# Reordering the Vector engine's residue work for the layer-2 and layer-0 weights inside the per-sample loop

A Trainium2 kernel in raw Bass, reviewed for correctness before it was run.

## The reference

~~~python
import numpy as np
import jax
import jax.numpy as jnp
def _softmax(x, axis=-1):
    return jax.nn.softmax(x, axis=axis)
def _gelu(x):
    return jax.nn.gelu(x, approximate=True)
def _silu(x):
    return jax.nn.silu(x)
def _sigmoid(x):
    return jax.nn.sigmoid(x)
def _layernorm(x, axis=-1, eps=1e-05):
    m = jnp.mean(x, axis=axis, keepdims=True)
    v = jnp.var(x, axis=axis, keepdims=True)
    return (x - m) / jnp.sqrt(v + eps)
def _scatter_add(tgt, idx, src, axis=0):
    return tgt.at[idx].add(src)
def _segment_sum(src, seg, n):
    return jax.ops.segment_sum(src, seg, n)
kernel_name = 'mk_cond_resid_d4_seqx_r2_0e01d8'
def setup_inputs(seed: int=0):
    np.random.seed(seed)
    _w = jnp.asarray
    def _rec_inputs():
        import jax
        import jax.numpy as jnp
        _rk = jax.random.key(seed)
        x = -0.0003929 + 0.9999 * jax.random.normal(jax.random.fold_in(_rk, 1), (128, 128, 512), jnp.float32)
        _lenS = 128 - jax.random.randint(jax.random.fold_in(_rk, 7), (128,), 0, max(1, 128 // 4) + 1, jnp.int32)
        _lenS2 = 128 - jax.random.randint(jax.random.fold_in(_rk, 8), (128,), 0, max(1, 128 // 4) + 1, jnp.int32)
        itok_B_0_7 = jax.random.randint(jax.random.fold_in(_rk, 11), (128,), 0, 8, jnp.int32)
        condB_deltat = jax.random.uniform(jax.random.fold_in(_rk, 12), (128,), jnp.float32, 0.0, 1.99976)
        itok_B_0_63 = jax.random.randint(jax.random.fold_in(_rk, 13), (128,), 0, 64, jnp.int32)
        itok_B_0_8 = jax.random.randint(jax.random.fold_in(_rk, 14), (128,), 0, 9, jnp.int32)
        return (x, itok_B_0_7, condB_deltat, itok_B_0_63, itok_B_0_8)
    x, itok_B_0_7, condB_deltat, itok_B_0_63, itok_B_0_8 = _rec_inputs()
    def _L0_cond_setup():
        import jax, jax.numpy as jnp
        import numpy as np
        S, O, H = (8, 512, 512)
        B, N = (32, 256)
        key = jax.random.key(seed)
        k1, k2, k3, k4 = jax.random.split(key, 4)
        x = jax.random.normal(k1, (B, N, H), dtype=jnp.float32)
        subject_id = jax.random.randint(k2, (B,), 0, S)
        wbound = jnp.sqrt(2.0 / 6.0) * jnp.sqrt(3.0 / H)
        weight = jax.random.uniform(k3, (S, O, H), minval=-wbound, maxval=wbound, dtype=jnp.float32)
        bbound = 1.0 / jnp.sqrt(H)
        bias = jax.random.uniform(k4, (S, O), minval=-bbound, maxval=bbound, dtype=jnp.float32)
        return {'x': x, 'subject_id': subject_id, 'weight': weight, 'bias': bias}
    _L0_cond_all = _L0_cond_setup()
    _L0_cond_in = {k: v for k, v in _L0_cond_all.items() if k in ('weight', 'bias')}
    del _L0_cond_all
    def _L1_cond_setup():
        import jax, jax.numpy as jnp
        import numpy as np
        B, F, T = (128, 64, 512)
        key = jax.random.key(seed)
        k1, k2, k3, k4 = jax.random.split(key, 4)
        x = jax.random.normal(k1, (B, 2 * F, T), dtype=jnp.float32)
        delta_t = jax.random.uniform(k2, (B,), dtype=jnp.float32, minval=0.5, maxval=2.0)
        amplitudes = jax.random.uniform(k3, (F,), dtype=jnp.float32, minval=0.7, maxval=1.3)
        frequencies = jax.random.uniform(k4, (F,), dtype=jnp.float32, minval=0.0, maxval=2.0 * np.pi)
        return {'x': x, 'delta_t': delta_t, 'amplitudes': amplitudes, 'frequencies': frequencies}
    _L1_cond_all = _L1_cond_setup()
    _L1_cond_in = {k: v for k, v in _L1_cond_all.items() if k in ('amplitudes', 'frequencies')}
    del _L1_cond_all
    def _L2_cond_setup():
        import jax, jax.numpy as jnp
        import numpy as np
        NUM_CATEGORIES = 64
        INPUT_DIM = 512
        HIDDEN_DIM = 512
        B = 128
        S = 64
        key = jax.random.key(seed)
        kx, kc, kw = jax.random.split(key, 3)
        x = jax.random.normal(kx, (B, S, INPUT_DIM), dtype=jnp.float32)
        cat_ids = jax.random.randint(kc, (B,), 0, NUM_CATEGORIES, dtype=jnp.int32)
        W = 0.02 * jax.random.normal(kw, (NUM_CATEGORIES, INPUT_DIM, HIDDEN_DIM), dtype=jnp.float32)
        b = jnp.zeros((NUM_CATEGORIES, HIDDEN_DIM), dtype=jnp.float32)
        return {'x': x, 'cat_ids': cat_ids, 'W': W, 'b': b}
    _L2_cond_all = _L2_cond_setup()
    _L2_cond_in = {k: v for k, v in _L2_cond_all.items() if k in ('W', 'b')}
    del _L2_cond_all
    def _L3_cond_setup():
        import jax, jax.numpy as jnp
        import numpy as np
        LN_EPS = 1e-05
        key = jax.random.key(seed)
        ks = jax.random.split(key, 8)
        B, S, H, A, L = (32, 1024, 512, 128, 10)
        return {'hidden_states': jax.random.normal(ks[0], (B, S, H), dtype=jnp.float32), 'language_ids': jax.random.randint(ks[1], (B,), 0, L, dtype=jnp.int64), 'W1': jax.random.normal(ks[2], (L, H, A), dtype=jnp.float32) * (1.0 / np.sqrt(H)), 'b1': jnp.zeros((L, A), dtype=jnp.float32), 'W2': jax.random.normal(ks[3], (L, A, H), dtype=jnp.float32) * (1.0 / np.sqrt(A)), 'b2': jnp.zeros((L, H), dtype=jnp.float32), 'gamma': jnp.ones((L, H), dtype=jnp.float32), 'beta': jnp.zeros((L, H), dtype=jnp.float32)}
    _L3_cond_all = _L3_cond_setup()
    _L3_cond_in = {k: v for k, v in _L3_cond_all.items() if k in ('W1', 'b1', 'W2', 'b2', 'gamma', 'beta')}
    del _L3_cond_all
    return {'x': x, 'itok_B_0_7': itok_B_0_7, 'condB_deltat': condB_deltat, 'itok_B_0_63': itok_B_0_63, 'itok_B_0_8': itok_B_0_8, 'L0_cond_weight': _L0_cond_in['weight'], 'L0_cond_bias': _L0_cond_in['bias'], 'L1_cond_amplitudes': _L1_cond_in['amplitudes'], 'L1_cond_frequencies': _L1_cond_in['frequencies'], 'L2_cond_W': _L2_cond_in['W'], 'L2_cond_b': _L2_cond_in['b'], 'L3_cond_W1': _L3_cond_in['W1'], 'L3_cond_b1': _L3_cond_in['b1'], 'L3_cond_W2': _L3_cond_in['W2'], 'L3_cond_b2': _L3_cond_in['b2'], 'L3_cond_gamma': _L3_cond_in['gamma'], 'L3_cond_beta': _L3_cond_in['beta']}
def reference(x, itok_B_0_7, condB_deltat, itok_B_0_63, itok_B_0_8, L0_cond_weight, L0_cond_bias, L1_cond_amplitudes, L1_cond_frequencies, L2_cond_W, L2_cond_b, L3_cond_W1, L3_cond_b1, L3_cond_W2, L3_cond_b2, L3_cond_gamma, L3_cond_beta):
    import jax
    import jax.numpy as jnp
    def _L0_cond_ref(x, subject_id, weight, bias):
        import jax, jax.numpy as jnp
        import numpy as np
        S, O, H = (8, 512, 512)
        B, N = (32, 256)
        W = weight[subject_id]
        b = bias[subject_id]
        y = jnp.einsum('bnh,boh->bno', x, W) + b[:, None, :]
        return y
    def _L1_cond_ref(x, delta_t, amplitudes, frequencies):
        import jax, jax.numpy as jnp
        import numpy as np
        B, F, T = (128, 64, 512)
        Bn = x.shape[0]
        Fn = amplitudes.shape[0]
        a = amplitudes[None, :] ** delta_t[:, None]
        ang = frequencies[None, :] * delta_t[:, None]
        c = a * jnp.cos(ang)
        s = a * jnp.sin(ang)
        xr = x.reshape(Bn, Fn, 2, -1)
        x0, x1 = (xr[:, :, 0], xr[:, :, 1])
        out0 = c[..., None] * x0 - s[..., None] * x1
        out1 = s[..., None] * x0 + c[..., None] * x1
        return jnp.stack([out0, out1], axis=2).reshape(x.shape)
    def _L2_cond_ref(x, cat_ids, W, b):
        import jax, jax.numpy as jnp
        import numpy as np
        NUM_CATEGORIES = 64
        INPUT_DIM = 512
        HIDDEN_DIM = 512
        B = 128
        S = 64
        selected_W = W[cat_ids]
        selected_b = b[cat_ids]
        out = jnp.einsum('bsd,bdh->bsh', x, selected_W) + selected_b[:, None, :]
        return out
    def _L3_cond_ref(hidden_states, language_ids, W1, b1, W2, b2, gamma, beta):
        import jax, jax.numpy as jnp
        import numpy as np
        LN_EPS = 1e-05
        w1 = W1[language_ids]
        w2 = W2[language_ids]
        h = jnp.einsum('bsh,bha->bsa', hidden_states, w1) + b1[language_ids][:, None, :]
        h = jax.nn.relu(h)
        adapted = jnp.einsum('bsa,bah->bsh', h, w2) + b2[language_ids][:, None, :]
        x = hidden_states + adapted
        mean = jnp.mean(x, axis=-1, keepdims=True)
        var = jnp.mean(jnp.square(x - mean), axis=-1, keepdims=True)
        normed = (x - mean) * jax.lax.rsqrt(var + LN_EPS)
        return normed * gamma[language_ids][:, None, :] + beta[language_ids][:, None, :]
    x = x + _L0_cond_ref(x, itok_B_0_7, L0_cond_weight, L0_cond_bias)
    x = x + _L1_cond_ref(x, condB_deltat, L1_cond_amplitudes, L1_cond_frequencies)
    x = x + _L2_cond_ref(x, itok_B_0_63, L2_cond_W, L2_cond_b)
    x = x + _L3_cond_ref(x, itok_B_0_8, L3_cond_W1, L3_cond_b1, L3_cond_W2, L3_cond_b2, L3_cond_gamma, L3_cond_beta)
    return x
_drawn_inputs = setup_inputs
def setup_inputs(seed=0):
    import zlib
    import numpy as np
    out = dict(_drawn_inputs(seed))
    spreads = {'L2_cond_b': (0.0, 0.1),
     'L3_cond_b1': (0.0, 0.331),
     'L3_cond_b2': (0.0, 0.1),
     'L3_cond_gamma': (1.0, 0.2),
     'L3_cond_beta': (0.0, 0.1)}
    factors = {}
    for name, (base, spread) in spreads.items():
        noise = np.random.default_rng([zlib.crc32(name.encode()), seed]).standard_normal(out[name].shape)
        drawn = base * np.exp(spread * noise) if base else spread * noise
        out[name] = jnp.asarray(drawn.astype(out[name].dtype))
    for name, factor in factors.items():
        out[name] = (out[name] * factor).astype(out[name].dtype)
    return out
~~~

## The kernel before

This version passed the check below.

Parts that the change does not touch are left out, as marked.

~~~python
import concourse.bass as bass
from concourse import mybir
from contextlib import ExitStack
fp32 = mybir.dt.float32
fp32r = mybir.dt.float32r
i32 = mybir.dt.int32
ALU = mybir.AluOpType
ACT = mybir.ActivationFunctionType
LN_EPS = 1e-5
PI = 3.14159265358979
PI_BELOW = 3.1415925
TWO_PI = (6.28125, 1.9350051879882812e-3, 3.0199159819388e-7)
ROUND = 12582912.0
def conditioned_residual_stack(
    nc: bass.Bass,
    xT: bass.AP,
    subject: bass.AP,
    category: bass.AP,
    language: bass.AP,
    delta_t: bass.AP,
    W0T: bass.AP,
    b0: bass.AP,
# ... lines 23 to 33 left out
):
    B, P, C, N = xT.shape
    S, D = b0.shape
    K = b2.shape[0]
    L, A = b1T.shape[1], b1T.shape[0]
    XB, WB, RB, X3B, OB = 4, 3, 4, 2, 3
    LAST = B - 1
    WD = C * D
    RAW, RAWB = 7, 5
    FIRST_ROUNDED = 3
    PERIOD, HEAD, TAIL = 12, 2, 6
    ctx = ExitStack()
    with ctx:
        def sb(name, shape, dt=fp32):
            return ctx.enter_context(nc.sbuf_tensor(name, shape, dt))
        def pb(name, shape):
            return ctx.enter_context(nc.psum_tensor(name, shape, fp32))
        def sem(name):
            return ctx.enter_context(nc.semaphore(name))
# ... lines 53 to 112 left out
        F = N // 2
# ... lines 114 to 122 left out
        E = B + 1
# ... lines 124 to 128 left out
        sample_rows = nc.dram_tensor("sample_rows", [B, 3 * D], fp32, kind="Internal").ap()
        id_rows = yb[0][0:1, 0:2 * B].bitcast(i32)
        token_row, ones_row = yb[0][0:1, 2 * B:2 * B + 2 * N], x3[0][0:1, 0:P]
        KL = K + L
# ... lines 133 to 632 left out
                if FIRST_ROUNDED <= s < FIRST_ROUNDED + len(wup_parts):
                    act.wait_ge(wup_loaded, 16)
                    round_wup(s - FIRST_ROUNDED)
                if s < LAST - 1:
                    round_x(s + 2)
                    round_w0(s + 2, first)
                if s < LAST:
                    round_w2(s + 1, 0)
                if s < LAST - 1:
                    make_diag(s + 2)
                copy_x3T(s, lang)
                if s < LAST:
                    round_x2T(s + 1)
                    round_w2(s + 1, 1)
            relu_h(LAST, lang)
            round_h(LAST)
            square(LAST - 1)
            square(LAST)
        @block.vector
        def _(dve):
            chain = [0]
            def link(ins):
                chain[0] += 1
                ins.then_inc(chained, 1)
                dve.wait_ge(chained, chain[0])
            def angles(part):
                if part == 0:
                    dve.wait_ge(token_values_made, 1)
                    dve.wait_ge(dt_loaded, 16)
                    link(dve.tensor_scalar(ang.rearrange("p (e n) -> p e n", e=2),
                                           freq_row[:, ::2].unsqueeze(1).broadcast_to([P, 2, F]), dt_col, None, ALU.mult))
                    link(dve.tensor_scalar(turns[:, 0:F], ang[:, 0:F], 0.5 / PI, 0.0, ALU.mult, ALU.add))
                    link(dve.tensor_scalar(turns[:, F:2 * F], ang[:, F:2 * F], 0.5 / PI, 0.25, ALU.mult, ALU.add))
                    link(dve.tensor_scalar(turns, turns, ROUND, None, ALU.add))
                    link(dve.tensor_scalar(turns, turns, ROUND, None, ALU.subtract))
                    return
                link(dve.scalar_tensor_tensor(out=angle, in0=turns, scalar=-TWO_PI[0], in1=ang,
                                              op0=ALU.mult, op1=ALU.add))
                for part in TWO_PI[1:]:
                    link(dve.scalar_tensor_tensor(out=angle, in0=turns, scalar=-part, in1=angle,
                                                  op0=ALU.mult, op1=ALU.add))
                link(dve.tensor_scalar(angle[:, F:2 * F], angle[:, F:2 * F], 0.5 * PI, None, ALU.add))
                dve.tensor_scalar(angle, angle, PI_BELOW, -PI_BELOW, ALU.min, ALU.max).then_inc(angles_reduced, 1)
            ranks = rank_row.rearrange("p (i e) -> p e i", e=2)
            dve.wait_ge(places_made, 4)
            dve.wait_ge(consts_made, 3)
            link(dve.tensor_copy(places, iplaces))
            link(dve.tensor_copy(row_places, iplaces[:, 0:B]))
            link(dve.tensor_copy(cols[:, 0:1], places[:, B:E]))
            link(dve.tensor_scalar(places[:, 1:2], places[:, 1:2], 4.0 * S * B, None, ALU.add))
            link(dve.scalar_tensor_tensor(out=places[:, B:E], in0=ident[:, 1:2], scalar=4.0 * S * B,
                                          in1=places[:, B:E], op0=ALU.mult, op1=ALU.add))
            link(dve.tensor_copy(ranks[:, 0], irank_row[:, 0:B // 2]))
            link(dve.tensor_copy(ranks[:, 1], irank_row[:, B // 2:B]))
            link(dve.tensor_scalar(far_places, rank_row, B / 2.0, None, ALU.is_ge))
            dve.wait_ge(subjects_loaded, 32)
            link(dve.tensor_copy(subjects, isubjects))
            link(dve.scalar_tensor_tensor(out=keys, in0=subjects, scalar=float(B), in1=places,
                                          op0=ALU.mult, op1=ALU.add))
            for n, scalar in ((0, -2.0 * S * B), (1, float(S * B))):
                link(dve.tensor_scalar(alike, subjects, subjects[:, n:n + 1], None, ALU.is_equal))
                link(dve.scalar_tensor_tensor(out=keys, in0=alike, scalar=scalar, in1=keys, op0=ALU.mult, op1=ALU.add))
            dve.wait_ge(weights_made, 1)
            link(dve.scalar_tensor_tensor(out=compared, in0=keys[:, 0:B], scalar=keys[:, B:E], in1=weights,
                                          op0=ALU.is_lt, op1=ALU.mult, accum_out=rank))
            dve.tensor_scalar(onehot, rank_row, rank, None, ALU.is_equal).then_inc(onehot_made, 1)
            link(dve.tensor_scalar(later, rank, -2.0, 2.0 * B - 1.0, ALU.mult, ALU.add))
            link(dve.scalar_tensor_tensor(out=position, in0=rank, scalar=2.0, in1=later, op0=ALU.mult, op1=ALU.min))
            link(dve.tensor_scalar(far, rank, B / 2.0, None, ALU.is_ge))
            link(dve.tensor_scalar(reached, row_places, position, None, ALU.is_ge))
            dve.scalar_tensor_tensor(out=reached, in0=far_places, scalar=far, in1=reached, op0=ALU.is_equal,
                                     op1=ALU.mult).then_inc(onehot_made, 1)
            dve.wait_ge(small_loaded, 16 * 2)
            dve.tensor_copy(cols[:, 2:4], icols[:, 2:4]).then_inc(onehot_made, 1)
            link(dve.tensor_copy(cols[:, 1:2], subjects[:, B:E]))
            link(dve.tensor_tensor(weights[:, 1:2], subjects[:, 0:1], subjects[:, 1:2], ALU.not_equal))
            link(dve.tensor_tensor(compared[:, 1:2], compared[:, 1:2], weights[:, 1:2], ALU.mult))
            link(dve.scalar_tensor_tensor(out=same, in0=subjects[:, 0:B], scalar=subjects[:, B:E], in1=weights,
                                          op0=ALU.is_equal, op1=ALU.mult, accum_out=total))
            link(dve.scalar_tensor_tensor(out=same, in0=subjects[:, 0:B], scalar=subjects[:, B:E], in1=compared,
                                          op0=ALU.is_equal, op1=ALU.mult, accum_out=earlier))
            link(dve.scalar_tensor_tensor(out=later, in0=earlier, scalar=-2.0, in1=total, op0=ALU.mult, op1=ALU.add))
            link(dve.scalar_tensor_tensor(out=earlier, in0=later, scalar=far, in1=earlier, op0=ALU.mult, op1=ALU.add))
            dve.tensor_scalar(cols[:, 4:5], earlier, far, None, ALU.is_le).then_inc(onehot_made, 1)
            dve.tensor_scalar(picked[:, 0:K], row_places[:, 0:K], cols[:, 2:3], None, ALU.is_equal).then_inc(picks_made, 1)
            dve.tensor_scalar(picked[:, K:KL], row_places[:, 0:L], cols[:, 3:4], None, ALU.is_equal).then_inc(picks_made, 1)
            dve.wait_ge(x_hi_made, 1)
            dve.tensor_tensor(x_lo[0][:, :], x_in[0][:, :], x_hi[0][:, :].bitcast(fp32), ALU.subtract)\
                .then_inc(x_lo_made, 1)
            def coefficients():
                dve.wait_ge(power_made, 4)
                dve.wait_ge(trig_made, 1)
                for n, wide in enumerate((sin_of, cos_of)):
                    dve.tensor_tensor(wide.rearrange("p (f e) -> p f e", e=2),
                                      power.unsqueeze(2).broadcast_to([P, F, 2]),
                                      trig[:, n * F:(n + 1) * F].unsqueeze(2).broadcast_to([P, F, 2]), ALU.mult)\
                        .then_inc(coef_wide, 1)
            def make_mix(s):
                if s >= 1:
                    dve.wait_ge(mix_done, s)
                if s == 0:
                    dve.wait_ge(pair_made, 2)
                dve.wait_ge(diag_made, s + 1)
                dve.scalar_tensor_tensor(out=mix[:, :], in0=signed_swap[:, :], scalar=sin1[:, s:s + 1],
                                         in1=ps_diag[:, 0:N], op0=ALU.mult, op1=ALU.add).then_inc(mix_made, 1)
            def rest_of_early_w0(s, n):
                half = halves[n]
                dve.wait_ge(w0_hi_made[n], s + 1)
                dve.tensor_tensor(w0_lo[s][:, half], w0_in[s][:, half], w0_hi[s][:, half].bitcast(fp32),
                                  ALU.subtract).then_inc(w0_lo_made[s], 1)
            def rest_of_w0(s, parts, first):
                e = s % 2
                with dve.If(first):
                    dve.wait_ge(w2_hi_made, 2 * s - 1)
                    dve.wait_ge(l0_done, s - 1)
                    for n in parts:
                        half = halves[n]
                        dve.tensor_tensor(w0_lo[e][:, half], w0_in[e][:, half], w0_hi[e][:, half].bitcast(fp32),
                                          ALU.subtract).then_inc(w0_lo_made[e], 1)
            def rest_of_w2(s, n):
                half = halves[n]
                if s >= 1:
                    dve.wait_ge(l2_done, s)
                dve.wait_ge(w2_hi_made, 2 * s + n + 1)
                dve.tensor_tensor(w2_lo[:, half], w2_in[s % WB][:, half], w2_hi[:, half].bitcast(fp32),
                                  ALU.subtract).then_inc(w2_lo_made, 1)
            def finish_l0(s):
                if s >= 1:
                    dve.wait_ge(mix_done, s)
                if s < 2:
                    dve.wait_ge(b0_loaded[s], 16)
                dve.wait_ge(l0_done, s + 1)
                dve.tensor_tensor(x1[:, :], ps_l0[:, :], b0_sb[s % 2][:, :], ALU.add).then_inc(x1_made, 1)
            def rest_of_x2T(s):
                if s >= 1:
                    dve.wait_ge(l2_done, s)
                dve.wait_ge(x2T_hi_made, s + 1)
                dve.tensor_tensor(x2T_lo[:, :], ps_mix[:, :], x2T_hi[:, :].bitcast(fp32), ALU.subtract)\
                    .then_inc(x2T_lo_made, 1)
            def finish_l2(s):
                dve.wait_ge(l2_done, s + 1)
                if s >= 2:
                    dve.wait_ge(x3beta_made, s - 1)
                if s < 2:
                    dve.tensor_copy(x3[s % X3B][:, :], ps_l2[:, :]).then_inc(x3_made, 1)
                    return
                dve.wait_ge(rows_loaded[s % RB], landed(s, RB))
                dve.tensor_tensor(x3[s % X3B][:, :], ps_l2[:, :], rows[s % RB][:, bias_of], ALU.add).then_inc(x3_made, 1)
            def rest_of_wup(n):
                dve.wait_ge(wup_hi_made, n + 1)
                dve.tensor_tensor(wup_lo[:, wup_parts[n]], wup_sb[:, wup_parts[n]],
                                  wup_hi[:, wup_parts[n]].bitcast(fp32), ALU.subtract).then_inc(wup_lo_made, 1)
            def add_x3(s):
                y = ps_y[s % 2]
                dve.wait_ge(up_done, s + 1)
                if s >= 1:
                    dve.wait_ge(mean_made, s)
                dve.scalar_tensor_tensor(out=y[:, :], in0=y[:, :], scalar=1.0, in1=x3[s % X3B][:, :],
                                         op0=ALU.mult, op1=ALU.add, accum_out=y_sum[:, :]).then_inc(y_made, 1)
            def centre(s):
                y = ps_y[s % 2]
                if s < 2:
                    dve.wait_ge(rows_loaded[s], 16)
                dve.wait_ge(squares_made, s + 1)
                dve.scalar_tensor_tensor(out=y[:, :], in0=y[:, :], scalar=neg_mean[:, 0:1],
                                         in1=rows[s % RB][:, gamma_of],
                                         op0=ALU.add, op1=ALU.mult).then_inc(scaled_made, 1)
            def finish_norm(s):
                if s >= OB:
                    dve.wait_ge(out_stored[s % OB], landed(s, OB) - 16)
                dve.wait_ge(x3beta_made, s + 1)
                dve.wait_ge(scaled_made, s + 1)
                dve.wait_ge(rstd_made, s + 1)
                dve.scalar_tensor_tensor(out=yb[s % OB][:, :], in0=ps_y[s % 2][:, :], scalar=rstd[:, 0:1],
                                         in1=x3_beta[s % 2][:, :], op0=ALU.mult, op1=ALU.add).then_inc(out_made, 1)
            rest_of_early_w0(0, 0)
            rest_of_early_w0(0, 1)
            make_mix(0)
            finish_l0(0)
            rest_of_w2(0, 0)
            rest_of_x2T(0)
            rest_of_w2(0, 1)
            make_mix(1)
            dve.wait_ge(tables_loaded, 16 * 4)
            dve.tensor_tensor(beta_in[K:KL, :], beta_in[K:KL, :], row_tables[K:KL, :], ALU.subtract)\
                .then_inc(beta_made, 1)
            finish_l2(0)
            rest_of_early_w0(1, 0)
            rest_of_early_w0(1, 1)
            angles(0)
            finish_l0(1)
            dve.wait_ge(ids_made, 3)
            first = is_first(dve, 2)
            def in_two_turns(s):
                return 18 <= s < 110
            for s in range(1, B):
                rest_of_w2(s, 0)
                rest_of_x2T(s)
                if FIRST_ROUNDED < s <= FIRST_ROUNDED + len(wup_parts):
                    rest_of_wup(s - FIRST_ROUNDED - 1)
                if s < LAST:
                    rest_of_w0(s + 1, (1,) if in_two_turns(s + 1) else (0, 1), first)
                rest_of_w2(s, 1)
                if s == 1:
                    angles(1)
                    finish_l2(1)
                    coefficients()
                    finish_l0(2)
                    dve.wait_ge(coef_sorted, 1)
                    dve.tensor_scalar(cos1[:, 2:B], ps_y[1][:, 2:B], 1.0, None, ALU.add).then_inc(coef_made, 1)
                    dve.wait_ge(coef_made, 2)
                if s < LAST:
                    make_mix(s + 1)
                first = is_first(dve, s + 2) if s < LAST - 1 else None
                if s >= 2:
                    centre(s - 2)
                if s >= 2:
                    finish_l2(s)
                    finish_norm(s - 2)
                    if s < LAST:
                        finish_l0(s + 1)
                if in_two_turns(s + 2):
                    rest_of_w0(s + 2, (0,), first)
                add_x3(s - 1)
            centre(LAST - 1)
            finish_norm(LAST - 1)
            add_x3(LAST)
            centre(LAST)
            finish_norm(LAST)
        @block.tensor
        def _(pe):
            def stay_busy(n):
                for _ in range(n):
                    pe.matmul(ps_mix[:, 0:N], ident[:, :], ident[:, :], start=True, stop=True)
            pe.wait_ge(consts_made, 3)
            stay_busy(6)
            pe.wait_ge(weights_made, 2)
            pe.wait_ge(token_row_loaded, 16 * 2)
            pe.matmul(ps_y[1][:, 0:2 * N], ones_row, token_row, start=True, stop=True).then_inc(token_values_spread, 1)
            stay_busy(10)
            pe.wait_ge(onehot_made, 4)
            for n in range(4):
                pe.matmul(ps_x3T[0:1, n * B:(n + 1) * B], cols[:, n:n + 1], onehot, start=True, stop=True)
            pe.matmul(ps_l2[0:1, 0:B], cols[:, 4:5], onehot, start=True, stop=True)
            pe.matmul(ps_l2[0:1, B:2 * B], cols[:, 4:5], reached, start=True, stop=True).then_inc(sorted_done, 1)
            def turn_picks():
                pe.wait_ge(picks_made, 2)
                pe.transpose(ps_y[0][0:KL, 0:B], picked[:, 0:KL], ident[:, :]).then_inc(picks_turned, 1)
            def turn_bup():
                pe.wait_ge(tables_loaded, 16 * 4)
                for c in range(C):
                    mm = pe.transpose(ps_hT[:, c * L:(c + 1) * L], row_tables[K:KL, c * P:(c + 1) * P],
                                      ident[K:KL, K:KL])
                mm.then_inc(bup_turned, 1)
            def gather_rows():
                pe.wait_ge(token_values_made, 1)
                pe.wait_ge(cat_made, 1)
                pe.matmul(ps_y[1][:, :], cat_onehot[0:KL, :], row_tables[0:KL, :], start=True, stop=True)\
                    .then_inc(rows_gathered, 1)
                pe.matmul(ps_y[0][:, :], cat_onehot[K:KL, :], gamma_in[K:KL, :], start=True, stop=True)\
                    .then_inc(rows_gathered, 1)
            def gather_beta():
                pe.wait_ge(beta_made, 1)
                pe.wait_ge(mix_made, 2)
                pe.matmul(ps_diag[:, :], cat_onehot[K:KL, :], beta_in[K:KL, :], start=True, stop=True)\
                    .then_inc(rows_gathered, 1)
            def sort_coefficients():
                pe.wait_ge(rows_copied, 3)
                pe.wait_ge(coef_wide, 2)
                pe.matmul(ps_y[0][:, 0:B], sin_of, onehot, start=True, stop=True)
                pe.matmul(ps_y[1][:, 0:B], cos_of, onehot, start=True, stop=True).then_inc(coef_sorted, 1)
            def l0_front(s):
                if s >= 1:
                    pe.wait_ge(x1_made, s)
                pe.wait_ge(x_hi_made, s + 1)
                for c in range(C):
                    if s < 2 and c in (0, C // 2):
                        pe.wait_ge(w0_hi_made[c // (C // 2)], s + 1)
                    pe.matmul(ps_l0[:, :], x_hi[s % 2][:, c * N:(c + 1) * N], w0_hi[s % 2][:, c * D:(c + 1) * D],
                              start=(c == 0), stop=False)
                pe.wait_ge(x_lo_made, s + 1)
                for c in range(C // 2):
                    pe.matmul(ps_l0[:, :], x_lo[s % 2][:, c * N:(c + 1) * N], w0_hi[s % 2][:, c * D:(c + 1) * D],
                              start=False, stop=False)
            def l0_back(s):
                for c in range(C // 2, C):
                    pe.matmul(ps_l0[:, :], x_lo[s % 2][:, c * N:(c + 1) * N], w0_hi[s % 2][:, c * D:(c + 1) * D],
                              start=False, stop=False)
                for c in range(C):
                    if s < 2 and c in (0, C // 2):
                        pe.wait_ge(w0_lo_made[s], 3 + c // (C // 2))
                    mm = pe.matmul(ps_l0[:, :], x_hi[s % 2][:, c * N:(c + 1) * N], w0_lo[s % 2][:, c * D:(c + 1) * D],
                                   start=False, stop=(c == C - 1))
                mm.then_inc(l0_done, 1)
            def rotate(s):
                if s >= 1:
                    pe.wait_ge(x2T_lo_made, s)
                pe.wait_ge(mix_made, s + 1)
                pe.wait_ge(x1_made, s + 1)
                for c in range(C):
                    mm = pe.matmul(ps_mix[:, c * N:(c + 1) * N], x1[:, c * P:(c + 1) * P], mix[:, :],
                                   start=True, stop=True)
                mm.then_inc(mix_done, 1)
            def l2(s):
                if s >= 1:
                    pe.wait_ge(x3_made, s)
                if s < 2:
                    pe.wait_ge(cat_made, 1)
                    pe.wait_ge(tables_loaded, 16 * 4)
                    pe.matmul(ps_l2[:, :], cat_onehot[0:KL, s:s + 1].broadcast_to([KL, B]), row_tables[0:KL, :],
                              start=True, stop=False)
                pe.wait_ge(x2T_hi_made, s + 1)
                for c in range(C):
                    if c in (0, C // 2):
                        pe.wait_ge(w2_hi_made, 2 * s + 1 + c // (C // 2))
                    pe.matmul(ps_l2[:, :], x2T_hi[:, c * N:(c + 1) * N], w2_hi[:, c * D:(c + 1) * D],
                              start=(s >= 2 and c == 0), stop=False)
                pe.wait_ge(x2T_lo_made, s + 1)
                for c in range(C):
                    mm = pe.matmul(ps_l2[:, :], x2T_lo[:, c * N:(c + 1) * N], w2_hi[:, c * D:(c + 1) * D],
                                   start=False, stop=False)
                mm.then_inc(l2_hi_done, 1)
                for c in range(C):
                    if c in (0, C // 2):
                        pe.wait_ge(w2_lo_made, 2 * s + 1 + c // (C // 2))
                    mm = pe.matmul(ps_l2[:, :], x2T_hi[:, c * N:(c + 1) * N], w2_lo[:, c * D:(c + 1) * D],
                                   start=False, stop=(c == C - 1))
                mm.then_inc(l2_done, 1)
            def transpose_x3(s):
                if s >= 1:
                    pe.wait_ge(x3T_made, C * s)
                pe.wait_ge(x3_made, s + 1)
                for c in range(C):
                    mm = pe.transpose(ps_x3T[:, c * N:(c + 1) * N], x3[s % X3B][:, c * P:(c + 1) * P], ident[:, :])
                mm.then_inc(x3T_done, 1)
            def down(s):
                pe.wait_ge(w1_loaded[s % 2], landed(s, 2))
                if s >= 1:
                    pe.wait_ge(h_made, s)
                for c in range(C):
                    pe.wait_ge(x3T_made, C * s + c + 1)
                    mm = pe.matmul(ps_hT[:, :], w1_in[s % 2][:, c * A:(c + 1) * A], x3T[:, c * N:(c + 1) * N],
                                   start=(c == 0), stop=(c == C - 1))
                mm.then_inc(hT_done, 1)
            def up(s, offset):
                y = ps_y[s % 2]
                if s < RAW:
                    if s >= 2:
                        pe.wait_ge(out_made, s - 1)
                    pe.wait_ge(raw_loaded[s % RAWB], landed(s, RAWB))
                    pe.wait_ge(h_made, s + 1)
                    pe.matmul(y[:, :], h[:, :], wup_raw[s % RAWB][:, :], start=True, stop=True).then_inc(up_done, 1)
                    return
                here = bass.ds(offset, D)
                pe.wait_ge(out_made, s - 1)
                pe.wait_ge(h_hi_made, s - RAW + 1)
                if s == RAW:
                    pe.wait_ge(wup_hi_made, len(wup_parts))
                    pe.wait_ge(wup_lo_made, len(wup_parts))
                pe.matmul(y[:, :], h_hi[:, :], wup_hi[:, here], start=True, stop=False)
                pe.matmul(y[:, :], h_hi[:, :], wup_lo[:, here], start=False, stop=False)
                pe.wait_ge(h_lo_made, s - RAW + 1)
                pe.matmul(y[:, :], h_lo[:, :], wup_hi[:, here], start=False, stop=True).then_inc(up_done, 1)
            l0_front(0)
            l0_back(0)
            turn_picks()
            turn_bup()
            rotate(0)
            l2(0)
            gather_rows()
            gather_beta()
            transpose_x3(0)
            l0_front(1)
            l0_back(1)
            rotate(1)
            down(0)
            for s in range(1, B):
                if s < LAST:
                    l0_front(s + 1)
                l2(s)
                here = language_offset(pe, s - 1) if s - 1 >= RAW else None
                if s < LAST:
                    l0_back(s + 1)
                transpose_x3(s)
                if s == 1:
                    sort_coefficients()
                    pe.wait_ge(coef_made, 2)
                up(s - 1, here)
                if s < LAST:
                    rotate(s + 1)
                down(s)
            up(LAST, language_offset(pe, LAST))
def kernel(**inputs):
    import numpy as _np
    import concourse.bacc as _bacc
    from concourse import mybir as _mybir
    from concourse.bass_utils import run_bass_kernel_spmd as _run
    a = {name: _np.asarray(v) for name, v in inputs.items()}
    x = a["x"]
    B, N, D = x.shape
    P = 128
    C = D // P
    def feature_major(w):
# ... lines 1036 to 1059 left out
    for name in arrays:
        arrays[name] = _np.ascontiguousarray(arrays[name])
        args.append(nc.dram_tensor(name, arrays[name].shape, _mybir.dt.from_np(arrays[name].dtype),
                                   kind="ExternalInput").ap())
    args.append(nc.dram_tensor("out", (B, N, D), fp32, kind="ExternalOutput").ap())
# ... lines 1065 to 1068 left out
~~~

## The change

The kernel splits the layer-0 and layer-2 weight matrices into a rounded high part and a residue, and the Vector engine computes the residues with `rest_of_w2` and `rest_of_w0` in the per-sample loop. The change computes both halves of the current sample's layer-2 residue before the next sample's layer-0 residue. `l2(s)` runs before `l0_back(s + 1)` on the Tensor engine, so its operand becomes ready sooner. The conditional layer-0 work for the next subject then overlaps the layer-2 matmuls.

~~~diff
--- before.py
+++ after.py
@@ -829,11 +829,11 @@
                 rest_of_w2(s, 0)
                 rest_of_x2T(s)
                 if FIRST_ROUNDED < s <= FIRST_ROUNDED + len(wup_parts):
                     rest_of_wup(s - FIRST_ROUNDED - 1)
+                rest_of_w2(s, 1)
                 if s < LAST:
                     rest_of_w0(s + 1, (1,) if in_two_turns(s + 1) else (0, 1), first)
-                rest_of_w2(s, 1)
                 if s == 1:
                     angles(1)
                     finish_l2(1)
                     coefficients()
~~~

## The check

The check is the build for the chip, then a run in the instruction-level simulator with its race detector on. The run must end, and the outputs must be finite and agree with the reference within bounds. The ways it can end:

A. it passes
B. a data race: two accesses to the same memory (SBUF, PSUM or DRAM) that nothing orders, a PSUM bank conflict among them
C. a semaphore race: a wait that different increments can meet, or an increment or clear that is not ordered with a wait and can change what the wait sees
D. deadlock or hang: instructions wait on each other for ever, whether the build finds the cycle, the simulator stops, or the run times out
E. NaN or inf turns up in an output or on the way
F. wrong values: finite, but they differ from the reference by more than the check allows
G. a read of memory that was never written or still holds another tile's data, or an access out of bounds
H. the build refuses the kernel: no space, an operand or instruction that the hardware rules do not allow, or a check of the builder such as low-precision accumulation
I. the chip stops the program with an error

## The review, before the run

Only the Vector engine's program order changes. No wait or increment is edited, so the question is which orderings depended on the old position of `rest_of_w2(s, 1)`.

**w2_lo.** Written by `rest_of_w2`, read by `l2`.
- The write waits `l2_done >= s` and `w2_hi_made >= 2s+n+1`.
- The read waits `w2_lo_made >= 2s+1` and `2s+2`.
- The increments still come as half 0, then half 1, so the counts match on every trip. Safe.

**w0_lo write side.** `rest_of_w0(s + 1, ...)` waits `l0_done >= s`.
- The previous reader of `w0_lo[(s+1)%2]` is `l0_back(s-1)`, so the overwrite is guarded.
- `w2_hi_made >= 2s+1` stands in for "w0_hi(s+1) rounded". The Scalar engine issues `round_w0(s+2, first)` before `round_w2(s+1, 0)`, so this still holds.

**w0_lo read side.** This place deserves the least trust. `l0_back` waits on `w0_lo_made` only under `if s < 2 and c in (0, C // 2)`. From sample 2 on it has no wait at all, so an earlier wait of the Tensor engine must cover the residue.

In trip s the Tensor engine runs `l0_front(s + 1)`, `l2(s)`, `l0_back(s + 1)`. Its waits, besides those of `l2` for `cat_made` and `tables_loaded` at s = 1, are:
- `x1_made >= s+1`: from `finish_l0(s)`, the Vector engine's previous trip (for s = 1, before the loop).
- `x_hi_made` and `x_lo_made >= s+2`: inputs of sample s+1. `x_hi` is rounded on the Scalar engine; the producer of later `x_lo` is not shown, but the shown Vector loop does not make it.
- `x3_made >= s`: from `finish_l2(s-1)`, also before this trip's residues.
- `x2T_hi_made` and `w2_hi_made`: Scalar engine.
- `x2T_lo_made >= s+1`: from `rest_of_x2T(s)`, before `rest_of_w0(s+1)`.
- `w2_lo_made >= 2s+2`: from `rest_of_w2(s, 1)`.

Before the change, `rest_of_w2(s, 1)` followed `rest_of_w0(s + 1, ...)` on the in-order Vector queue. Reaching 2s+2 therefore proved that `w0_lo` of sample s+1 was complete. Now 2s+2 is posted first, and nothing between it and `l0_back(s + 1)` comes from a later Vector instruction.

Take s=1. `w2_lo_made` reaches 4, the Tensor engine finishes `l2(1)` and enters `l0_back(2)`. It reads `w0_lo[0]` while the Vector engine may still be writing that buffer.

**Does the branch run?** The write sits under `dve.If(first)`. With 8 random subjects over 128 samples, sorted into an even and an odd track, several subject changes fall at position 2 or later. At positions 18 to 109 half 0 is written a trip earlier (`in_two_turns`) and stays covered, but half 1 is exposed. Elsewhere both halves are.

**Timing.** Each half is `[128, 1024]` fp32 with two tensor inputs. The Trainium skill's "VectorE: DVE Perf Modes" puts fp32 `tensor_tensor` at one element per cycle at 0.96 GHz, so above 1 µs per half. After 2s+2 the Tensor engine has only two remaining `w2_lo` matmuls and two `x_lo` matmuls before its first `w0_lo` read. The overlap is plausible in time as well as unordered.

**Deadlock.** `rest_of_w2(s, 1)` needs `round_w2(s, 1)`, which follows `copy_x3T(s-1)` and `round_x2T(s)`. Those need `transpose_x3(s-1)` and `rotate(s)`, both issued in the Tensor engine's previous part of the program. None needs `rest_of_w0(s+1)`. No new cycle in the code shown.

**Semaphore counts.** `w0_lo_made`, `w2_lo_made`, `x1_made` and `mix_made` keep their totals. The order of increments within each is unchanged.

**Build, shapes, PSUM.** No operand, allocation or bank changes. Both `w0_lo` buffers are written by `rest_of_early_w0`, so a premature read finds the old subject's residue, not unwritten memory. If the detector missed it, the result would be the wrong low-order term: finite, and perhaps small.

Chances: A 5%, B 89%, C 2%, D 1%, E 0%, F 2%, G 1%, H 0%, I 0%.
Forecast: B

## The result

The version failed with a data race.

~~~text
RaceCondition: Single-core race (core 0)
READ(w0_lo0) without proper synchronization with prior op WRITE(w0_lo0) which is DVE instruction #319, but this READ is only synchronized with DVE instructions through #318.
Prior Instruction I-22174 : DVE TensorTensor wait:S[l0_done]>=29 out=[dt.float32r@w0_lo0_set+1024:[[2048, 128], [1, 1024]]] in=[dt.float32@w0_in0_set+1024:[[2048, 128], [1, 1024]], dt.float32@w0_hi0_set+1024:[[2048, 128], [1, 1024]]] op=AluOpType.subtract  update:S[w0_lo_made0]++1
Current Instruction I-29415 :  PE Matmult out=[dt.float32@ps_l0_set:[[512, 128], [1, 512]]] in=[dt.float32r@w0_lo0_set+1024:[[2048, 128], [1, 512]], dt.float32r@x_hi0_set+256:[[512, 128], [1, 128]]] start_tensor_calc=False stop_tensor_calc=False tile_size=(128, 128) tile_position=(0, 0) 
~~~

## The repair

A later version passed the same check. Against the failing version:

~~~diff
--- before.py
+++ after.py
@@ -824,20 +824,22 @@
             dve.wait_ge(ids_made, 3)
             first = is_first(dve, 2)
             def in_two_turns(s):
                 return 18 <= s < 110
             for s in range(1, B):
                 rest_of_w2(s, 0)
                 rest_of_x2T(s)
                 if FIRST_ROUNDED < s <= FIRST_ROUNDED + len(wup_parts):
                     rest_of_wup(s - FIRST_ROUNDED - 1)
+                if s == 1:
+                    rest_of_w0(s + 1, (0, 1), first)
                 rest_of_w2(s, 1)
-                if s < LAST:
+                if 2 <= s < LAST:
                     rest_of_w0(s + 1, (1,) if in_two_turns(s + 1) else (0, 1), first)
                 if s == 1:
                     angles(1)
                     finish_l2(1)
                     coefficients()
                     finish_l0(2)
                     dve.wait_ge(coef_sorted, 1)
                     dve.tensor_scalar(cos1[:, 2:B], ps_y[1][:, 2:B], 1.0, None, ALU.add).then_inc(coef_made, 1)
                     dve.wait_ge(coef_made, 2)
@@ -912,18 +914,20 @@
                               start=(c == 0), stop=False)
                 pe.wait_ge(x_lo_made, s + 1)
                 for c in range(C // 2):
                     pe.matmul(ps_l0[:, :], x_lo[s % 2][:, c * N:(c + 1) * N], w0_hi[s % 2][:, c * D:(c + 1) * D],
                               start=False, stop=False)
             def l0_back(s):
                 for c in range(C // 2, C):
                     pe.matmul(ps_l0[:, :], x_lo[s % 2][:, c * N:(c + 1) * N], w0_hi[s % 2][:, c * D:(c + 1) * D],
                               start=False, stop=False)
+                if s >= 3:
+                    pe.wait_ge(mix_made, s + 1)
                 for c in range(C):
                     if s < 2 and c in (0, C // 2):
                         pe.wait_ge(w0_lo_made[s], 3 + c // (C // 2))
                     mm = pe.matmul(ps_l0[:, :], x_hi[s % 2][:, c * N:(c + 1) * N], w0_lo[s % 2][:, c * D:(c + 1) * D],
                                    start=False, stop=(c == C - 1))
                 mm.then_inc(l0_done, 1)
             def rotate(s):
                 if s >= 1:
                     pe.wait_ge(x2T_lo_made, s)
~~~

## Which parts matter

Each of these was run through the same check:

- only the part of the repair at lines 833 to 834 (from `rest_of_w2(s, 1)`) of the failing version: failed with a data race, as before
- only the part of the repair at lines 921 to 921 (from `for c in range(C):`) of the failing version: passed the check

## Why

The cause is the move of `rest_of_w2(s, 1)` ahead of `rest_of_w0(s + 1, ...)` on the Vector engine. Nothing on the Tensor engine changed to match.

`l0_back(s)` reads `w0_lo[s % 2]`. It waits on `w0_lo_made` only under `if s < 2 and c in (0, C // 2)`. From sample 2 on, the read depended on an indirect cover. `l2(s)` waits for `w2_lo_made` at 2s+2 just before `l0_back(s + 1)`. In the old order, the instruction that posted 2s+2 came after the layer-0 residue in the in-order Vector queue. In the new order it comes before it, so the wait proves nothing about the residue.

The message fits with numbers.
- `rest_of_w0(s, ...)` waits `l0_done` at `s - 1`. The tool prints `wait:S[l0_done]>=29`, so the write is for sample 30, issued in Vector trip 29.
- `in_two_turns(30)` holds, so that call has `parts` equal to `(1,)`. Half 1 begins at element 1024, as in `w0_lo0_set+1024`. Half 0 was written in trip 28 by `rest_of_w0(s + 2, (0,), first)` and stayed covered.
- The reader has `x_hi0_set+256` and `w0_lo0_set+1024`, which with N=128 and D=512 is c=2 of an `l0_back` on an even sample. Sample 30 is the one issued next to this write.
- Tensor trip 29 waits for `w2_lo_made` at 60 in `l2(29)`, then enters `l0_back(30)`. The text "only synchronized with DVE instructions through #318", with the write at #319, fits a cover that stops at `rest_of_w2(29, 1)`. The tool does not name #318.

The line that removes the reported race is `pe.wait_ge(mix_made, s + 1)` under `if s >= 3`. The Vector engine issues `make_mix(s)` in trip s-1, after `rest_of_w0(s, ...)` in the new order, and raises `mix_made` to s+1. `make_mix` runs on every trip but the last, which has no next sample, unlike the increments of `w0_lo_made` under `dve.If(first)`, so a fixed count is valid. This part alone passed. It is a real ordering, not a silenced check.

The other part runs `rest_of_w0(s + 1, (0, 1), first)` before `rest_of_w2(s, 1)` in trip 1 only and starts the new order at `2 <= s`. Alone it failed as before. It restores the old cover for sample 2, which the new wait skips.

By reading, that gate is needed (not run). At s=2 the wait would ask for `mix_made` at 3. `make_mix(2)` comes after `dve.wait_ge(coef_sorted, 1)`, and `sort_coefficients()` comes after `l0_back(2)` on the Tensor engine. That would be a cycle.

With the wait alone, sample 2 still has no order if its branch runs. That version passed, and the failing run first reported sample 30. Both suggest that sample 2 does not begin a new subject with the checked inputs. No run shows the branch directly, so the trip-1 part is best read as cover for other inputs.

## On a chip

It could do harm: the matmul may read part of the old subject's residue in `w0_lo`, giving a wrong low-order term with no error raised. The Trainium skill's "Trainium Architecture — The Big Picture" says that the engines run in parallel and synchronize only through semaphores. Whether the overlap really occurs depends on timing that nothing shown measures.

## The review in hindsight

The review was right. The deciding step was to list the Tensor engine's waits in trip s before `l0_back(s + 1)` and ask where each one's producer sits in the new Vector order. That left "Now 2s+2 is posted first" with no later cover.

Its note that half 0 is written a trip earlier while "half 1 is exposed" at positions 18 to 109 matches the reported offset of 1024.

Two details are looser. The worked case was s=1, sample 2, but the tool reported sample 30, and a version that left sample 2 without the new wait passed. Whether `dve.If(first)` runs at sample 2 was not settled there.

The timing paragraph counted four matmuls before the first `w0_lo` read. In the range where only half 1 is exposed, two more come before the first exposed read, c=0 and c=1 of the `w0_lo` group. Neither detail touches the conclusion.

## What to carry to other kernels

When instructions on one in-order engine are reordered, list each read on other engines that has no wait of its own, and find the semaphore value that covered it. If the instruction posting that value now comes before the write, that cover is gone although every count is unchanged. Where the write is conditional and the reader waits for a fixed count, check that the replacement value is posted by a compute instruction or a drain that follows the write on the same engine, or by an instruction behind such a drain or behind a wait for the write, and that it is posted whether or not the branch is taken. Check too that its producer does not itself wait for the reader, if need be with a separate arrangement for the first trips.
